# A change to a kernel

A Trainium2 kernel in raw Bass. Each change is traced through the code before it is run; then its result is given, and at the end why.

## The inputs

From the reference program:

~~~python
kernel_name = 'mk_seq_postln_d1_jaxref_r8_15bff9'
_drawn_inputs = setup_inputs
def setup_inputs(seed: int=0):
    np.random.seed(seed)
    _w = jnp.asarray
    def _L0_attn_setup():
        import jax, jax.numpy as jnp
        import numpy as np
        B, S, E, H = (2, 256, 128, 16)
        D = E // H
        key = jax.random.key(seed)
        k1, k2, k3 = jax.random.split(key, 3)
        x = jax.random.normal(k1, (B, S, E), dtype=jnp.float32)
        lim_qkv = np.sqrt(6.0 / (E + 3 * E)).astype(np.float32)
        lim_out = np.sqrt(6.0 / (E + E)).astype(np.float32)
        w_qkv = jax.random.uniform(k2, (E, 3 * E), jnp.float32, -lim_qkv, lim_qkv)
        w_out = jax.random.uniform(k3, (E, E), jnp.float32, -lim_out, lim_out)
        return {'x': x, 'w_qkv': w_qkv, 'w_out': w_out}
    _L0_attn_in = _L0_attn_setup()
    def _L0_ffn_setup():
        import jax, jax.numpy as jnp
        import numpy as np
        B, S = (4, 256)
        D_MODEL, D_FF, N_EXPERTS, TOP_K = (128, 512, 8, 2)
        T = B * S
        CAPACITY_FACTOR, MIN_CAP = (1.25, 4)
        CAP = max(int(CAPACITY_FACTOR * (T * TOP_K / N_EXPERTS)), MIN_CAP)
        key = jax.random.key(seed)
        ks = jax.random.split(key, 6)
        def w(k, shape, fan):
            return jax.random.normal(k, shape, jnp.float32) * fan ** (-0.5)
        return {'x': jax.random.normal(ks[0], (B, S, D_MODEL), jnp.float32), 'Wr': w(ks[1], (D_MODEL, N_EXPERTS), D_MODEL), 'W1': w(ks[2], (N_EXPERTS, D_MODEL, D_FF), D_MODEL), 'b1': jnp.zeros((N_EXPERTS, D_FF), jnp.float32), 'W2': w(ks[3], (N_EXPERTS, D_FF, D_MODEL), D_FF), 'b2': jnp.zeros((N_EXPERTS, D_MODEL), jnp.float32), 'fw1': w(ks[4], (D_MODEL, D_FF), D_MODEL), 'fb1': jnp.zeros((D_FF,), jnp.float32), 'fw2': w(ks[5], (D_FF, D_MODEL), D_FF), 'fb2': jnp.zeros((D_MODEL,), jnp.float32)}
    _L0_ffn_in = _L0_ffn_setup()
    _d = {'L0_attn_x': _L0_attn_in['x'], 'L0_attn_w_qkv': _L0_attn_in['w_qkv'], 'L0_attn_w_out': _L0_attn_in['w_out'], 'L0_ffn_Wr': _L0_ffn_in['Wr'], 'L0_ffn_W1': _L0_ffn_in['W1'], 'L0_ffn_b1': _L0_ffn_in['b1'], 'L0_ffn_W2': _L0_ffn_in['W2'], 'L0_ffn_b2': _L0_ffn_in['b2'], 'L0_ffn_fw1': _L0_ffn_in['fw1'], 'L0_ffn_fb1': _L0_ffn_in['fb1'], 'L0_ffn_fw2': _L0_ffn_in['fw2'], 'L0_ffn_fb2': _L0_ffn_in['fb2']}
    _x0 = _d['L0_attn_x']
    _d['L0_attn_x'] = jax.random.normal(jax.random.fold_in(jax.random.key(seed), 1), (16, 512, 128), dtype=_x0.dtype)
    del _x0
    return _d
def setup_inputs(seed=0):
    import zlib
    import numpy as np
    out = dict(_drawn_inputs(seed))
    spreads = {'L0_ffn_b1': (0.0, 0.46),
     'L0_ffn_b2': (0.0, 0.316),
     'L0_ffn_fb1': (0.0, 0.1),
     'L0_ffn_fb2': (0.0, 0.1)}
    factors = {}
    for name, (base, spread) in spreads.items():
        noise = np.random.default_rng([zlib.crc32(name.encode()), seed]).standard_normal(out[name].shape)
        drawn = base * np.exp(spread * noise) if base else spread * noise
        out[name] = jnp.asarray(drawn.astype(out[name].dtype))
    for name, factor in factors.items():
        out[name] = (out[name] * factor).astype(out[name].dtype)
    return out
~~~

## The kernel

This version passes the check below. Parts that the changes do not touch are left out, as marked.

~~~python
from contextlib import ExitStack
import concourse.bass as bass
from concourse import mybir
F32 = mybir.dt.float32
BF16 = mybir.dt.bfloat16
U32 = mybir.dt.uint32
ALU = mybir.AluOpType
ACT = mybir.ActivationFunctionType
AX = mybir.AxisListType
P = 128
BATCH, S, E = 16, 512, 128
H = 16
D = E // H
ST = S // P
SCALE = 1.0 / float(D) ** 0.5
PARTS = 3
QK_ROWS = PARTS * PARTS * D
ROWS = QK_ROWS + PARTS
HALF = H // 2
GROUP = 4
NG = H // GROUP
VW = 32
BANKS = 3
TILES_B = H * ST
ORDER = (((0,), (0,)), ((1,), (1, 2)), ((2, 3), (3,)))
UNITS = NG * ST
EPS = 1e-5
def attention(nc, ctx, block, x_dram, wqkv_dram, wout_dram, ident_dram, z, moments):
    def sb(name, shape, dt):
        return ctx.enter_context(nc.sbuf_tensor(name, shape, dt))
    def ps(name, shape):
        return ctx.enter_context(nc.psum_tensor(name, shape, F32))
    def sem(name):
        return ctx.enter_context(nc.semaphore(name))
    parts_dram = nc.dram_tensor("qk_parts", [2, 2, PARTS, D, H, S], BF16, kind="Internal").ap()
# ... lines 36 to 88 left out
    TASK = {0: "max1", 1: "norm3", 2: "xT", 3: "outT", 4: "proj", 5: "norm0", 6: "q", 7: "k", 8: "v",
            9: "norm1", 10: "max0", 13: "norm2"}
    PRO = 8
    def before_bank(n):
        return n - BANKS + 1 if n >= BANKS else n - (TILES_B - 1) % BANKS if n == 0 else n - BANKS
    def has(task, b):
        if b is None:
            return True
        if task in ("norm3", "outT", "proj"):
            return b > 0
        if task in ("xT", "q", "k"):
            return b < BATCH - 2
        if task in ("max0", "v"):
            return b < BATCH - 1
        return True
    def tasks_before(b, known, u):
        n = sum(1 for v in TASK if v < u and has(TASK[v], known))
        if known is None or known >= 1:
            late = 0
            if known is not None and known == BATCH - 1:
                late = 3
            return 12 * b + 5 - late + n
        return PRO + n
    def batches(engine, body):
        for b in (0, 1):
            body(b, b % 2, b)
        with engine.Fori(1, BATCH // 2 - 1) as i:
            for c in (0, 1):
                body(2 * i + c, c, None)
        for b in (BATCH - 2, BATCH - 1):
            body(b, b % 2, b)
# ... lines 120 to 128 left out
        def parts_to_dram(b, c):
            sp.wait_ge(parts_done, 2 * b + 2)
            for qk in range(2):
                for n in range(PARTS):
                    sp.dma_start(parts_dram[c, qk, n].rearrange("d h s -> h d s"),
                                 part[qk][:, n, :]).then_inc(parts_out, 16)
        def stack_load(b, c, half):
            sp.wait_ge(parts_out, 96 * b + 96)
            hs = slice(half * HALF, (half + 1) * HALF)
            for n in range(PARTS):
                rows = slice(n * PARTS * D, (n + 1) * PARTS * D)
                for r in range(PARTS):
                    sub = slice((n * PARTS + r) * D, (n * PARTS + r + 1) * D)
                    sp.dma_start(q_stack[c][sub, hs, :], parts_dram[c, 0, n, :, hs, :]).then_inc(stack_in[c][half], 16)
                sp.dma_start(k_stack[c][rows, hs, :],
                             parts_dram[c, 1].rearrange("n d h s -> (n d) h s")[:, hs, :]).then_inc(stack_in[c][half], 16)
        def rows(b, c, half):
            sp.wait_ge(mpart3, 2 * b + half + 1)
            for n in range(PARTS):
                sp.dma_start(q_stack[c][QK_ROWS + n:QK_ROWS + n + 1, half * HALF:(half + 1) * HALF, :],
                               max_part[half][:, n, :]).then_inc(mrow_in[half], 16)
# ... lines 150 to 155 left out
        def body(b, c, known):
            rows(b, c, 1)
            if known is None or known < BATCH - 2:
                sp.dma_start(x_stage[c][:, :, :], x_tok[b + 2]).then_inc(load_x[c], 16)
                parts_to_dram(b + 2, c)
                sp.wait_ge(scores_b, TILES_B * b + TILES_B // 2)
                stack_load(b + 2, c, 0)
            if known is None or known < BATCH - 1:
                rows(b + 1, 1 - c, 0)
            if known is None or known < BATCH - 2:
                sp.wait_ge(scores_b, TILES_B * b + TILES_B)
                stack_load(b + 2, c, 1)
        batches(sp, body)
    @block.gpsimd
    def _(pool):
        for n, tile in enumerate([k_stack[0][64:P, :, :], k_stack[1][64:P, :, :],
                                  v_ones[0][:, :, :, :], v_ones[1][:, :, :, :]]):
            nc.gpsimd.memset(tile, 1.0).then_inc(ones_set, 1)
            pool.wait_ge(ones_set, n + 1)
        def split(b, qk):
            n = 2 * b + qk
            pool.wait_ge(part2_done, n + 1)
            nc.gpsimd.tensor_tensor(part[qk][:, 2, :], rest[qk][:, :], part[qk][:, 1, :],
                                    ALU.subtract).then_inc(parts_done, 1)
        for b in (0, 1):
            for qk in (0, 1):
                split(b, qk)
        def body(b, c, known):
            if known is None or known < BATCH - 2:
                for qk in (0, 1):
                    split(b + 2, qk)
# ... lines 187 to 189 left out
        def misc_turn(count):
            pe.wait_ge(misc_rd, count)
        def t_xT(b, c, count):
            if isinstance(b, int):
                pe.wait_ge(load_x[c], 16 * (b // 2) + 16)
            else:
                pe.wait_ge(load_x[c], 8 * (b - c) + 16)
            misc_turn(count)
            for t in range(ST):
                last = nc.tensor.transpose(misc_ps[:, t * P:(t + 1) * P], x_stage[c][:, t, :], ident[:, :])
            last.then_inc(misc_wr, 1)
        def t_qk(b, c, count, qk):
            misc_turn(count)
            nc.tensor.matmul(misc_ps[:, :], w_qkv[:, qk * E:(qk + 1) * E], xT[c][:, :],
                             start=True, stop=True).then_inc(misc_wr, 1)
        def t_v(b, c, count):
            misc_turn(count)
            for t in range(ST):
                last = nc.tensor.matmul(misc_ps[:, t * P:(t + 1) * P], xT[c][:, t * P:(t + 1) * P],
                                        w_qkv[:, 2 * E:3 * E], start=True, stop=True)
            last.then_inc(misc_wr, 1)
        def t_max(b, half, count):
            pe.wait_ge(max_done, 64 * b + 32 * half + 32)
            misc_turn(count)
            nc.tensor.transpose(misc_ps[0:HALF * ST, 0:P], neg_max[half][:, :, :].rearrange("p h t -> p (h t)"),
                                ident[:, :]).then_inc(misc_wr, 1)
        def t_norm(b, g, count):
            pe.wait_ge(raw_done, NG * b + g + 1)
            misc_turn(count)
            for t in range(ST):
                last = nc.tensor.transpose(misc_ps[:, t * P:(t + 1) * P], out_raw[g % 2][:, t * P:(t + 1) * P],
                                           ident[:, :])
            last.then_inc(misc_wr, 1)
        def t_outT(b, c, count):
            misc_turn(count)
            for t in range(ST):
                last = nc.tensor.transpose(misc_ps[:, t * P:(t + 1) * P],
                                           out_tok[c][:, t, :, :].rearrange("p h d -> p (h d)"), ident[:, :])
            last.then_inc(misc_wr, 1)
        def t_proj(b, count):
            misc_turn(count)
            for t in range(ST):
                last = nc.tensor.matmul(misc_ps[:, t * P:(t + 1) * P], outT[:, t * P:(t + 1) * P], w_out[:, :],
                                        start=True, stop=True)
            last.then_inc(misc_wr, 1)
        def score_max(b, c, h, tiles=range(ST)):
            if h % HALF == 0 and 0 in tiles:
                pe.wait_ge(stack_in[c][h // HALF], 96 * (b - c) + 192)
            for t in tiles:
                n = ST * h + t
                if not isinstance(b, int) or b > 0 or n >= BANKS:
                    pe.wait_ge(max_done, TILES_B * b + before_bank(n))
                nc.tensor.matmul(max_ps[:, n % BANKS, :], q_stack[c][0:QK_ROWS, h, t * P:(t + 1) * P],
                                 k_stack[c][0:QK_ROWS, h, :], start=True, stop=True).then_inc(scores_a, 1)
        def score_exp(b, c, u, heads):
            g, t = u // ST, u % ST
            if u % (UNITS // 2) == 0 and 0 in heads:
                pe.wait_ge(mrow_in[u // (UNITS // 2)], 48 * b + 48)
            for j in heads:
                h = g * GROUP + j
                n = GROUP * u + j
                if not isinstance(b, int) or b > 0 or n >= BANKS:
                    pe.wait_ge(exp_done, TILES_B * b + before_bank(n))
                nc.tensor.matmul(exp_ps[:, n % BANKS, :], k_stack[c][0:ROWS, h, t * P:(t + 1) * P],
                                 q_stack[c][0:ROWS, h, :], start=True, stop=True).then_inc(scores_b, 1)
        def pv(b, v_slot, u):
            g, t = u // ST, u % ST
            pe.wait_ge(exp_done, TILES_B * b + GROUP * u + GROUP)
            if t == 0 and (not isinstance(b, int) or (b, g) != (0, 0)):
                pe.wait_ge(raw_done, NG * b + g)
            for j in range(GROUP):
                mm = nc.tensor.matmul(pv_ps[VW * j:VW * (j + 1), :], v_ones[v_slot][:, t, g * GROUP + j, :],
                                      probs[u % 2][:, j, :], start=(t == 0), stop=(t == ST - 1))
            mm.then_inc(pv_done, 1)
# ... lines 264 to 317 left out
        def exps(b, u):
            if not isinstance(b, int) or 16 * b + u >= 2:
                act.wait_ge(pv_done, 16 * b + u - 1)
            for j in range(GROUP):
                n = GROUP * u + j
                act.wait_ge(scores_b, TILES_B * b + n + 1)
                nc.scalar.activation(probs[u % 2][:, j, :], exp_ps[:, n % BANKS, :], ACT.Exp,
                                     scale=SCALE).then_inc(exp_done, 1)
        def e_xT(b, c, count):
            act.wait_ge(misc_wr, count + 1)
            nc.scalar.copy(xT[c][:, :], misc_ps[:, :]).then_inc(misc_rd, 1)
        def e_part1(b, count, qk):
            act.wait_ge(misc_wr, count + 1)
            if not isinstance(b, int) or b >= 1:
                act.wait_ge(parts_out, 96 * b)
            nc.scalar.copy(part[qk][:, 0, :], misc_ps[:, :]).then_inc(part1_done, 1)
        def e_part2(b, count, qk):
            act.wait_ge(misc_rd, count + 1)
            nc.scalar.copy(part[qk][:, 1, :], rest[qk][:, :]).then_inc(part2_done, 1)
        def e_v(b, c, count):
            act.wait_ge(misc_wr, count + 1)
            nc.scalar.copy(v_ones[c][:, :, :, 0:D], misc_ps[:, :].rearrange("p (t h d) -> p t h d", t=ST, h=H)
                           ).then_inc(misc_rd, 1)
        def e_max(b, half, count):
            act.wait_ge(misc_wr, count + 1)
            if not isinstance(b, int) or b >= 1:
                act.wait_ge(mrow_in[half], 48 * b)
            nc.scalar.copy(max_part[half][:, 0, :], misc_ps[0:HALF * ST, 0:P]).then_inc(mpart1, 1)
        def e_outT(b, count):
            act.wait_ge(misc_wr, count + 1)
            nc.scalar.copy(outT[:, :], misc_ps[:, :]).then_inc(misc_rd, 1)
        def e_raw(b, g, count):
            act.wait_ge(pv_done, 16 * b + 4 * g + 4)
            act.wait_ge(misc_wr, count)
            nc.scalar.copy(out_raw[g % 2][:, :], pv_ps[:, :]).then_inc(raw_done, 1)
# ... lines 353 to 394 left out
    def _(dve):
        def maxima(b, h):
            for t in range(ST):
                dve.wait_ge(scores_a, 64 * b + 4 * h + t + 1)
                if h % HALF == 0 and t == 0 and (not isinstance(b, int) or b >= 1):
                    dve.wait_ge(mpart1, 2 * b - 1 + h // HALF)
                nc.vector.tensor_reduce(neg_max[h // HALF][:, h % HALF, t:t + 1], max_ps[:, (ST * h + t) % BANKS, :], AX.X, ALU.max,
                                        negate=True).then_inc(max_done, 1)
        def d_rest1(b, qk):
            n = 2 * b + qk
            dve.wait_ge(part1_done, n + 1)
            if not isinstance(b, int) or b >= 1:
                dve.wait_ge(parts_done, n - 1)
            nc.vector.tensor_tensor(rest[qk][:, :], misc_ps[:, :], part[qk][:, 0, :], ALU.subtract
                                    ).then_inc(misc_rd, 1)
        def d_max(b, half, count):
            n = 2 * b + half
            dve.wait_ge(mpart1, n + 1)
            mp, mr = max_part[half], max_rest[half]
            nc.vector.tensor_tensor(mr[:, 0, :], misc_ps[0:HALF * ST, 0:P], mp[:, 0, :], ALU.subtract).then_inc(misc_rd, 1)
            dve.wait_ge(misc_rd, count + 1)
            nc.vector.tensor_copy(mp[:, 1, :], mr[:, 0, :]).then_inc(mpart2, 1)
            dve.wait_ge(mpart2, n + 1)
            nc.vector.tensor_tensor(mp[:, 2, :], mr[:, 0, :], mp[:, 1, :], ALU.subtract).then_inc(mpart3, 1)
        def d_norm(b, c, g, count):
            n = NG * b + g
            dve.wait_ge(misc_wr, count + 1)
            view = misc_ps[:, :].rearrange("p (t j w) -> p t j w", t=ST, w=VW)
            nc.vector.reciprocal(inv_den[:, :, :], view[:, :, :, D]).then_inc(inv_done, 1)
            dve.wait_ge(inv_done, n + 1)
            nc.vector.tensor_tensor(out_tok[c][:, :, g * GROUP:(g + 1) * GROUP, :], view[:, :, :, 0:D],
                                    inv_den[:, :, :].unsqueeze(3).to_broadcast([P, ST, GROUP, D]), ALU.mult
                                    ).then_inc(misc_rd, 1)
        def d_z(b, count):
# ... lines 429 to 436 left out
            dve.wait_ge(stats_done, b + 1)
            nc.vector.tensor_scalar(zb, z_stage[:, :, :], 1.0, None, ALU.mult).then_inc(z_kept, 1)
            for t in range(ST):
                last = nc.vector.bn_aggr(tile_moments[:, t, :], tile_stats[:, t, :])
            last.then_inc(aggr_done, 1)
            dve.wait_ge(aggr_done, b + 1)
            nc.vector.tensor_tensor(moments[:, bass.ds(b * ST, ST), :], tile_moments[:, :, :], eps_col[:, :, :],
                                    ALU.add).then_inc(moments_kept, 1)
        nc.vector.memset(eps_col[:, :, 0:1], 0.0)
        nc.vector.memset(eps_col[:, :, 1:2], EPS)
# ... lines 447 to 479 left out
TILES = BATCH * S // P
CHUNKS = BATCH
WAYS = 4
GROUPS = CHUNKS // WAYS
TOK = BATCH * S
FF, EXP, CAP = 512, 8, 320
FC = FF // P
ET = -(-CAP // P)
ET_ROWS = [min(P, CAP - t * P) for t in range(ET)]
FULL = CAP // P
SLOT_TILES = EXP * ET
NOWHERE = 4096.0
ONE_HOT = 16
NHOT = 2 * TILES // ONE_HOT
NV = 6
RANK0 = GROUPS
HOT0 = 9
HOT_END = HOT0 + NHOT // 2 + 1
def feed_forward(nc, ctx, block, w, z, moments, out_dram):
    def sb(name, shape, dt=F32):
        return ctx.enter_context(nc.sbuf_tensor(name, shape, dt))
    def ps(name, shape):
        return ctx.enter_context(nc.psum_tensor(name, shape, F32))
    def sem(name):
        return ctx.enter_context(nc.semaphore(name))
    x1_rows = nc.dram_tensor("x1_rows", [TOK, E], F32, kind="Internal").ap()
    sum_rows = nc.dram_tensor("sum_rows", [TOK + ET * P, E], F32, kind="Internal").ap()
# ... lines 507 to 511 left out
    fb2 = sb("fb2_sb", [P, E])
    w1 = sb("w1_sb", [P, EXP, FF])
    w2 = sb("w2_sb", [P, EXP, FC, E])
    b1 = sb("b1_sb", [P, EXP, FC])
    b2 = sb("b2_sb", [P, EXP, E])
# ... lines 517 to 519 left out
    slot_lo = sb("slot_lo", [P, P])
    slot_hi = sb("slot_hi", [P, SLOT_TILES])
    spare = sb("spare", [P, SLOT_TILES])
    upto = sb("upto", [P, P], BF16)
    ones = sb("ones_bf", [P, P], BF16)
    zero = sb("f_zero", [P, E])
    rstd = sb("rstd", [P, TILES])
    std = sb("std", [P, TILES])
    x1T = sb("x1T", [P, CHUNKS, S])
    hidden = [sb(f"hidden{i}", [P, FC, S]) for i in range(2)]
    y_fb = sb("y_fb", [P, TILES, E])
    gathered = sb("gathered", [P, SLOT_TILES, E])
    gatheredT = sb("gatheredT", [P, SLOT_TILES, P])
    logits = sb("logits", [P, TILES, EXP])
    r8 = [sb(f"r8_{i}", [P, TILES, EXP]) for i in range(4)]
    zc, oh1, oh2, slot_of = r8
    cand = logits
    r1 = [sb(f"r1_{i}", [P, TILES]) for i in range(12)]
    m1, e2, s1, s2, sum8, den, free, elig, before, keep, a1, a2 = r1
    zeros = sb("zeros", [P, TILES])
    over = sb("over", [P, TILES])
    elig_b = sb("elig_b", [P, TILES], BF16)
    before_b = sb("before_b", [P, TILES], BF16)
    slot_u = sb("slot_u", [P, TILES], U32)
    part_u = sb("part_u", [P, TILES], U32)
    slot_c = sb("slot_c", [P, TILES])
    hi_c = [sb(f"hi_c{i}", [P, TILES]) for i in range(2)]
    lo_c = [sb(f"lo_c{i}", [P, TILES]) for i in range(2)]
    learn = [sb(f"learn{i}", [P, TILES, NV - 1], BF16) for i in range(2)]
    flat = gathered[:, :, :].rearrange("p t e -> p (t e)").bitcast(BF16)
    one_lo = [flat[:, ONE_HOT * P * i:ONE_HOT * P * (i + 1)].rearrange("p (j s) -> p j s", j=ONE_HOT) for i in range(2)]
    flat = gatheredT[:, :, :].rearrange("p t e -> p (t e)").bitcast(BF16)
    hot_w = ONE_HOT * SLOT_TILES * NV
    one_hi = [flat[:, hot_w * i:hot_w * (i + 1)].rearrange("p (j s v) -> p j s v", j=ONE_HOT, v=NV) for i in range(2)]
    logitT = gathered[:, 0:ST, :].rearrange("p t e -> p (t e)")
    found = sb("found", [P, SLOT_TILES, NV])
    dest = sb("dest", [P, SLOT_TILES])
    slot_w = sb("slot_w", [P, SLOT_TILES])
    tmp_s = sb("tmp_s", [P, SLOT_TILES])
    from_row = sb("from_row", [P, SLOT_TILES], U32)
    to_row = sb("to_row", [P, SLOT_TILES], U32)
    sums, result = z, y_fb
    stats2 = sb("stats2", [P, TILES, 6])
    shift2 = sb("shift2", [P, TILES])
    eps_col = sb("f_eps", [P, 1])
    tr_ps = ps("tr_ps", [P, S])
# ... lines 566 to 589 left out
    y_wr = sem("y_wr")
    y_rd = sem("y_rd")
    fb_done = sem("fb_done")
    elig_done = sem("elig_done")
    rank_wr = sem("rank_wr")
    hot_done = sem("hot_done")
    hot_used = sem("hot_used")
    rows_done = sem("rows_done")
    gather_in = [sem(f"gather_in{e}") for e in range(EXP)]
    zc_done = sem("zc_done")
    logit_e = sem("logit_e")
    sum_ready = sem("sum_ready")
    sum_out = sem("sum_out")
# ... lines 603 to 614 left out
    def by_chunk(rows):
        return rows.rearrange("(c t p) e -> c p t e", p=P, t=ST)
# ... lines 617 to 619 left out
    N_ROUTE, N_FB, N_CONST, N_EXP = 2 * 16, 4 * 16, 6 * 16, 4 * 16
    def chunk_tiles(k):
        return bass.ds(k * ST, ST)
    @block.sync
    def _(sp):
# ... lines 625 to 646 left out
        with sp.Fori(0, CHUNKS) as k:
            sp.wait_ge(sum_ready, k + 1)
            sp.dma_start(sum_view[k], z[:, chunk_tiles(k), :]).then_inc(sum_out, 16)
        sp.wait_ge(scatter_out, 16 * SLOT_TILES)
        for k in range(CHUNKS):
            sp.dma_start(sums[:, chunk_tiles(k), :], sums_view[k]).then_inc(sum_load[k], 16)
# ... lines 653 to 658 left out
    def _(pool):
        nc.gpsimd.memset(w_r[:, :], 0.0).then_inc(consts, 1)
        nc.gpsimd.memset(ones[:, :], 1.0).then_inc(consts, 1)
        nc.gpsimd.memset(zero[:, :], 0.0).then_inc(consts, 1)
        def add_fb2(k):
            pool.wait_ge(y_rd, k + 1)
            yb = y_fb[:, chunk_tiles(k), :]
            nc.gpsimd.tensor_tensor(yb, yb, fb2[:, :].unsqueeze(1).to_broadcast([P, ST, E]), ALU.add
                                    ).then_inc(fb_done, 1)
        def gather(e):
            for t in range(ET):
                n = ET_ROWS[t]
                s = e * ET + t
                pool.indirect_dma_start(out=gathered[0:n, s, :], out_offset=None, in_=x1_rows,
                                        in_offset=bass.IndirectOffsetOnAxis(ap=from_row[0:n, s:s + 1], axis=0)
                                        ).then_inc(gather_in[e], 16)
        def scatter(e):
            pool.wait_ge(weighed, e + 1)
            if e > 0:
                pool.wait_ge(scatter_out, 16 * ET * e)
            for t in range(ET):
                n = ET_ROWS[t]
                s = e * ET + t
                pool.indirect_dma_start(out=sum_rows, out_offset=bass.IndirectOffsetOnAxis(ap=to_row[0:n, s:s + 1], axis=0),
                                        in_=gathered[0:n, s, :], in_offset=None,
                                        compute_op=ALU.add).then_inc(scatter_out, 16)
        pool.wait_ge(ld_fb, N_FB)
        with pool.Fori(0, HOT_END) as k:
            add_fb2(k)
        pool.wait_ge(rows_done, 1)
        pool.wait_ge(x1_out, 16 * CHUNKS)
        for e in range(EXP):
            gather(e)
            if e % 2 == 1 and HOT_END + e // 2 < CHUNKS:
                add_fb2(HOT_END + e // 2)
        pool.wait_ge(sum_out, 16 * CHUNKS)
        pool.wait_ge(spare_out, 16 * ET)
        for e in range(EXP):
            scatter(e)
        for k in range(CHUNKS):
            pool.wait_ge(shift2_done, k + 1)
            tile = k * ST + ST - 1
            nc.gpsimd.tensor_scalar(result[:, tile, :], sums[:, tile, :], rstd[:, tile:tile + 1], shift2[:, tile:tile + 1],
                                    ALU.mult, ALU.add).then_inc(out_ready2, 1)
    @block.tensor
    def _(pe):
        pe.wait_ge(ld_route, N_ROUTE)
        def ranks(e):
            pe.wait_ge(elig_done, e + 1)
            nc.tensor.matmul(rank_ps[:, 0:TILES], upto[:, :], elig_b[:, :], start=True, stop=False)
            nc.tensor.matmul(rank_ps[:, 0:TILES], ones[:, :], before_b[:, :], start=False, stop=True).then_inc(rank_wr, 1)
        def hots(n):
            pe.wait_ge(hot_done, n + 1)
            for j in range(ONE_HOT):
                mm = nc.tensor.matmul(hot_ps, one_lo[n % 2][:, j, :], one_hi[n % 2][:, j, :, :].rearrange("p t v -> p (t v)"),
                                      start=(n == 0 and j == 0), stop=(n == NHOT - 1 and j == ONE_HOT - 1))
            mm.then_inc(hot_used, 1)
        def layer1(k, half):
            for f in range(half * FC // 2, (half + 1) * FC // 2):
                if k > 0:
                    pe.wait_ge(h_rd, FC * (k - 1) + f + 1)
                nc.tensor.matmul(h_ps[:, f, :], fw1[:, f * P:(f + 1) * P], x1T[:, k, :],
                                 start=True, stop=True).then_inc(h_wr, 1)
        def layer2(k, half):
            if half == 0:
                pe.wait_ge(h_rd, FC * k + FC)
                if k > 0:
                    pe.wait_ge(y_rd, k)
            for t in range(half * ST // 2, (half + 1) * ST // 2):
                for f in range(FC):
                    mm = nc.tensor.matmul(y_ps[:, t * P:(t + 1) * P], hidden[k % 2][:, f, t * P:(t + 1) * P], fw2[:, f, :],
                                          start=(f == 0), stop=(f == FC - 1))
            if half == 1:
                mm.then_inc(y_wr, 1)
        def chunk_T(k):
            pe.wait_ge(x1_ready, k + 1)
            if k > 0:
                pe.wait_ge(tr_rd, k)
            for t in range(ST):
                mm = nc.tensor.transpose(tr_ps[:, t * P:(t + 1) * P], z[:, k * ST + t, :], ident[:, :])
            mm.then_inc(tr_wr, 1)
        def router(g):
            pe.wait_ge(tr_rd, g * WAYS + WAYS)
            for j in range(WAYS):
                mm = nc.tensor.matmul(logit_ps[VW * j:VW * (j + 1), :], w_r[:, :], x1T[:, g * WAYS + j, :],
                                      start=True, stop=True)
            mm.then_inc(lt_wr, 1)
        def back(g):
            pe.wait_ge(lt_kept, g + 1)
            if g > 0:
                pe.wait_ge(lg_kept, g)
            for t in range(ST):
                mm = nc.tensor.transpose(rank_ps[:, t * P:(t + 1) * P], logitT[:, t * P:(t + 1) * P], ident[:, :])
            mm.then_inc(lg_wr, 1)
# ... lines 753 to 768 left out
        for half in (0, 1):
            layer1(GROUPS, half)
        back(GROUPS - 1)
        for half in (0, 1):
            layer2(GROUPS - 1, half)
        pe.wait_ge(consts, 2)
        pe.wait_ge(lg_kept, GROUPS)
        for k in range(GROUPS, CHUNKS):
            for half in range(4):
                if half >= 2:
                    layer2(k, half - 2)
                elif k + 1 < CHUNKS:
                    layer1(k + 1, half)
                if half % 2 == 1 and RANK0 <= k < RANK0 + EXP // 2:
                    ranks((k - RANK0) * 2 + half // 2)
                n = 2 * (k - HOT0) + (half - 3) // 2
                if half % 2 == 1 and 0 <= n < NHOT:
                    hots(n)
        def rows_T(e):
            pe.wait_ge(gather_in[e], 16 * ET)
            if e >= 2:
                pe.wait_ge(tr_rd, CHUNKS + e - 1)
            for t in range(ET):
                n = ET_ROWS[t]
                mm = nc.tensor.transpose(tr_b[e % 2][:, t * P:t * P + n], gathered[0:n, e * ET + t, :], ident[0:n, 0:n])
            mm.then_inc(tr_wr, 1)
        def expert2(e):
            pe.wait_ge(h_rd, FC * (CHUNKS + e) + FC)
            if e >= 2:
                pe.wait_ge(weighed, e - 1)
            elif e == 0:
                pe.wait_ge(y_rd, CHUNKS)
            for t in range(ET):
                n = ET_ROWS[t]
                for f in range(FC):
                    mm = nc.tensor.matmul(y_e[e % 2][0:n, t * P:(t + 1) * P], hidden[e % 2][:, f, t * P:t * P + n],
                                          w2[:, e, f, :], start=(f == 0), stop=(f == FC - 1))
            mm.then_inc(y_wr, 1)
# ... lines 807 to 821 left out
    def _(act):
        nc.scalar.activation(std[:, :], moments[:, :, 1], ACT.Sqrt).then_inc(std_done, 1)
        def keep_x1T(k):
            act.wait_ge(tr_wr, k + 1)
            nc.scalar.copy(x1T[:, k, :], tr_ps[:, :]).then_inc(tr_rd, 1)
        def keep_router(g):
            act.wait_ge(lt_wr, g + 1)
            nc.scalar.copy(logitT, logit_ps[:, :]).then_inc(lt_kept, 1)
        def keep_logits(g):
            act.wait_ge(lg_wr, g + 1)
            nc.scalar.copy(logits[:, g * WAYS * ST:(g + 1) * WAYS * ST, :].rearrange("p (j t) e -> p t j e", t=ST),
                           rank_ps[:, :].rearrange("p (t j x) -> p t j x", t=ST, x=VW)[:, :, :, 0:EXP]).then_inc(lg_kept, 1)
        def gelus(k, width, bias, tiles=range(FC)):
            for f in tiles:
                act.wait_ge(h_wr, FC * k + f + 1)
                if f == 0 and k >= 2:
                    act.wait_ge(y_wr, k - 1)
                nc.scalar.activation(hidden[k % 2][:, f, 0:width], h_ps[:, f, 0:width], ACT.Gelu,
                                     bias=bias[:, f:f + 1]).then_inc(h_rd, 1)
        def keep_y(k):
            act.wait_ge(y_wr, k + 1)
            nc.scalar.copy(y_fb[:, chunk_tiles(k), :], y_ps[:, :].rearrange("p (t e) -> p t e", t=ST)
                           ).then_inc(y_rd, 1)
        for g in range(GROUPS):
# ... lines 846 to 857 left out
            keep_router(g)
        gelus(GROUPS, S, fb1)
        keep_logits(GROUPS - 1)
        keep_y(GROUPS - 1)
        for k in range(GROUPS + 1, CHUNKS):
            gelus(k, S, fb1)
            keep_y(k - 1)
            if k == RANK0 + 2:
                act.wait_ge(zc_done, 1)
                nc.scalar.activation(cand[:, :, :], zc[:, :, :], ACT.Exp).then_inc(logit_e, 1)
                nc.scalar.activation(e2[:, :], e2[:, :], ACT.Exp).then_inc(logit_e, 1)
        keep_y(CHUNKS - 1)
        def keep_T(e):
            act.wait_ge(tr_wr, CHUNKS + e + 1)
            nc.scalar.copy(gatheredT[:, e * ET:(e + 1) * ET, :].rearrange("p t e -> p (t e)")[:, 0:CAP],
                           tr_b[e % 2][:, 0:CAP]).then_inc(tr_rd, 1)
        act.wait_ge(ld_exp, N_EXP)
        keep_T(0)
        for e in range(EXP):
            if e + 1 < EXP:
                keep_T(e + 1)
            gelus(CHUNKS + e, CAP, b1[:, e, :])
        def normalise(k):
            act.wait_ge(shift2_done, k + 1)
            for tile in range(k * ST, k * ST + ST - 1):
                last = nc.scalar.activation(result[:, tile, :], sums[:, tile, :], ACT.Identity,
                                            scale=rstd[:, tile:tile + 1], bias=shift2[:, tile:tile + 1])
            last.then_inc(out_ready, 1)
        for k in range(CHUNKS):
            ts = slice(k * ST, (k + 1) * ST)
            act.wait_ge(aggr2_done, k + 1)
            nc.scalar.activation(std[:, ts], moments[:, ts, 1], ACT.Sqrt, bias=eps_col[:, 0:1]).then_inc(std2_done, 1)
            if k > 0:
                normalise(k - 1)
        normalise(CHUNKS - 1)
    @block.vector
    def _(dve):
        done = [0]
        def step(ins):
            done[0] += 1
            ins.then_inc(v, 1)
            dve.wait_ge(v, done[0])
        def each(col, n=EXP):
            return col.unsqueeze(2).to_broadcast([P, TILES, n])
        vec = nc.vector
        dve.wait_ge(std_done, 1)
        step(vec.reciprocal(rstd[:, :], std[:, :]))
        with dve.Fori(0, CHUNKS) as k:
            for t in range(ST):
                tile = bass.ds(k * ST + t, 1)
                row = z[:, tile, :].rearrange("p a e -> p (a e)")
                last = vec.tensor_scalar(row, row, moments[:, tile, 0:1].rearrange("p a e -> p (a e)"), rstd[:, tile],
                                         ALU.subtract, ALU.mult)
            last.then_inc(x1_ready, 1)
        dve.wait_ge(ld_const, N_CONST)
        vec.tensor_copy(upto[:, :], upto_f[:, :])
        for c in (0, 1):
            step(vec.tensor_copy(learn[c][:, :, 0:2], token_f[:, :, :]))
        vec.memset(eps_col[:, :], EPS)
        vec.memset(zeros[:, :], 0.0)
        step(vec.memset(free[:, :], 1.0))
        dve.wait_ge(lg_kept, GROUPS)
        wide = order[:, :].unsqueeze(1).to_broadcast([P, TILES, EXP])
        step(vec.tensor_reduce(m1[:, :], logits[:, :, :], AX.X, ALU.max))
# ... lines 922 to 926 left out
        step(vec.scalar_tensor_tensor(slot_of[:, :, :], oh1[:, :, :], -1000.0, zc[:, :, :], ALU.mult, ALU.add))
        step(vec.tensor_reduce(e2[:, :], slot_of[:, :, :], AX.X, ALU.max))
        step(vec.tensor_tensor(cand[:, :, :], slot_of[:, :, :], each(e2[:, :]), ALU.is_equal))
        step(vec.tensor_tensor(cand[:, :, :], cand[:, :, :], wide, ALU.mult))
        step(vec.tensor_reduce(m1[:, :], cand[:, :, :], AX.X, ALU.max))
        step(vec.tensor_tensor(oh2[:, :, :], cand[:, :, :], each(m1[:, :]), ALU.is_equal))
        dve.sem_inc(zc_done, 1)
        for e in range(EXP):
            step(vec.tensor_tensor(elig[:, :], oh1[:, :, e], oh2[:, :, e], ALU.add))
            step(vec.tensor_tensor(elig[:, :], elig[:, :], free[:, :], ALU.mult))
            vec.tensor_copy(elig_b[:, :], elig[:, :])
            step(vec.tensor_tensor_scan(before[:, :], elig[:, :], zeros[:, :], 0.0, ALU.add, ALU.add))
            vec.tensor_tensor(before_b[:, :], before[:, :], elig[:, :], ALU.subtract).then_inc(elig_done, 1)
            dve.wait_ge(rank_wr, e + 1)
            step(vec.scalar_tensor_tensor(keep[:, :], rank_ps[:, 0:TILES], float(CAP), elig[:, :], ALU.is_le, ALU.mult))
            vec.scalar_tensor_tensor(slot_of[:, :, e], rank_ps[:, 0:TILES], float(e * ET * P), keep[:, :], ALU.add, ALU.mult)
            step(vec.tensor_tensor(elig[:, :], elig[:, :], keep[:, :], ALU.subtract))
            step(vec.tensor_tensor(free[:, :], free[:, :], elig[:, :], ALU.subtract))
        step(vec.tensor_scalar(over[:, :], free[:, :], -1.0, 1.0, ALU.mult, ALU.add))
        dve.wait_ge(logit_e, 2)
        step(vec.tensor_reduce(sum8[:, :], cand[:, :, :], AX.X, ALU.add))
        step(vec.reciprocal(s1[:, :], sum8[:, :]))
        step(vec.tensor_tensor(s2[:, :], s1[:, :], e2[:, :], ALU.mult))
        step(vec.tensor_tensor(den[:, :], s1[:, :], s2[:, :], ALU.add))
        step(vec.tensor_scalar(den[:, :], den[:, :], 1e-9, None, ALU.max))
        step(vec.reciprocal(den[:, :], den[:, :]))
        step(vec.tensor_tensor(den[:, :], den[:, :], free[:, :], ALU.mult))
        for c, (oh, s_) in enumerate(((oh1, s1), (oh2, s2))):
            step(vec.tensor_tensor(s_[:, :], s_[:, :], den[:, :], ALU.mult))
            for i in range(PARTS):
                step(vec.tensor_copy(learn[c][:, :, 2 + i], s_[:, :]))
                if i < PARTS - 1:
                    step(vec.tensor_tensor(s_[:, :], s_[:, :], learn[c][:, :, 2 + i], ALU.subtract))
            step(vec.tensor_tensor(zc[:, :, :], slot_of[:, :, :], oh[:, :, :], ALU.mult))
            step(vec.tensor_reduce(slot_c[:, :], zc[:, :, :], AX.X, ALU.add))
            step(vec.tensor_scalar(elig[:, :], slot_c[:, :], 0.0, None, ALU.is_gt))
            step(vec.scalar_tensor_tensor(elig[:, :], elig[:, :], -NOWHERE - 1.0, slot_c[:, :], ALU.mult, ALU.add))
            step(vec.tensor_scalar(elig[:, :], elig[:, :], NOWHERE, None, ALU.add))
            step(vec.tensor_copy(slot_u[:, :], elig[:, :]))
            step(vec.tensor_scalar(part_u[:, :], slot_u[:, :], P - 1, None, ALU.bitwise_and))
            step(vec.tensor_copy(lo_c[c][:, :], part_u[:, :]))
            step(vec.tensor_scalar(part_u[:, :], slot_u[:, :], P.bit_length() - 1, None, ALU.logical_shift_right))
            step(vec.tensor_copy(hi_c[c][:, :], part_u[:, :]))
        def add_fb(k):
            dve.wait_ge(fb_done, k + 1)
            for t in range(ST):
                tile = z[:, bass.ds(k * ST + t, 1), :].rearrange("p a e -> p (a e)")
                yt = y_fb[:, bass.ds(k * ST + t, 1), :].rearrange("p a e -> p (a e)")
                last = vec.scalar_tensor_tensor(tile, yt, over[:, bass.ds(k * ST + t, 1)], tile, ALU.mult, ALU.add)
            last.then_inc(sum_ready, 1)
        for n in range(NHOT):
            c, t0 = n // (NHOT // 2), n % (NHOT // 2) * ONE_HOT
            ts = slice(t0, t0 + ONE_HOT)
            if n >= 2:
                dve.wait_ge(hot_used, n - 1)
            lo = lo_c[c][:, ts].unsqueeze(2).to_broadcast([P, ONE_HOT, P])
            vec.tensor_tensor(one_lo[n % 2], lo, slot_lo[:, :].unsqueeze(1).to_broadcast([P, ONE_HOT, P]), ALU.is_equal)
            hot = one_hi[n % 2]
            hi = hi_c[c][:, ts].unsqueeze(2).to_broadcast([P, ONE_HOT, SLOT_TILES])
            step(vec.tensor_tensor(hot[:, :, :, 0], hi,
                                   slot_hi[:, :].unsqueeze(1).to_broadcast([P, ONE_HOT, SLOT_TILES]), ALU.is_equal))
            vec.tensor_tensor(hot[:, :, :, 1:NV], hot[:, :, :, 0:1].to_broadcast([P, ONE_HOT, SLOT_TILES, NV - 1]),
                              learn[c][:, ts, :].unsqueeze(2).to_broadcast([P, ONE_HOT, SLOT_TILES, NV - 1]),
                              ALU.mult).then_inc(hot_done, 1)
        dve.wait_ge(hot_used, NHOT)
        step(vec.tensor_copy(found[:, :, :], hot_ps.rearrange("p (t v) -> p t v", v=NV)))
        step(vec.scalar_tensor_tensor(dest[:, :], found[:, :, 1], float(P), found[:, :, 2], ALU.mult, ALU.add))
        vec.tensor_copy(from_row[:, :], dest[:, :])
        step(vec.tensor_tensor(tmp_s[:, :], found[:, :, 0], spare[:, :], ALU.mult))
        step(vec.tensor_tensor(tmp_s[:, :], spare[:, :], tmp_s[:, :], ALU.subtract))
        step(vec.tensor_tensor(tmp_s[:, :], tmp_s[:, :], dest[:, :], ALU.add))
        step(vec.tensor_copy(to_row[:, :], tmp_s[:, :]))
        step(vec.tensor_tensor(slot_w[:, :], found[:, :, 4], found[:, :, 5], ALU.add))
        vec.tensor_tensor(slot_w[:, :], slot_w[:, :], found[:, :, 3], ALU.add).then_inc(rows_done, 1)
        dve.wait_ge(x1_out, 16 * CHUNKS)
        with dve.Fori(0, CHUNKS) as k:
            add_fb(k)
        dve.wait_ge(rows_done, 1)
        dve.wait_ge(ld_exp, N_EXP)
        for e in range(EXP):
            dve.wait_ge(y_wr, CHUNKS + e + 1)
            y = y_e[e % 2][:, :].rearrange("p (t e) -> p t e", e=E)
# ... lines 1009 to 1017 left out
        def invert(k):
            ts = slice(k * ST, (k + 1) * ST)
            dve.wait_ge(std2_done, k + 1)
            vec.reciprocal(rstd[:, ts], std[:, ts]).then_inc(rstd2_done, 1)
        def shift(k):
            ts = slice(k * ST, (k + 1) * ST)
            dve.wait_ge(rstd2_done, k + 1)
            vec.scalar_tensor_tensor(shift2[:, ts], moments[:, ts, 0], -1.0, rstd[:, ts], ALU.mult, ALU.mult
                                     ).then_inc(shift2_done, 1)
# ... lines 1027 to 1041 left out
def program(nc, x, w_qkv, w_out, w, out):
    with nc.sbuf_tensor("z", [P, TILES, E], F32) as z, nc.sbuf_tensor("moments", [P, TILES, 2], F32) as moments:
        with ExitStack() as ctx:
            block = ctx.enter_context(nc.Block())
            nc.disable_value_cache = True
            attention(nc, ctx, block, x, w_qkv, w_out, w["ident"], z, moments)
            nc.disable_value_cache = False
        with ExitStack() as ctx:
            block = ctx.enter_context(nc.Block())
            feed_forward(nc, ctx, block, w, z, moments, out)
_INPUTS = ["L0_attn_x", "L0_attn_w_qkv", "L0_attn_w_out", "L0_ffn_Wr", "L0_ffn_W1", "L0_ffn_W2", "L0_ffn_fw1",
           "L0_ffn_fw2", "L0_ffn_fb2"]
def kernel(**inputs):
# ... lines 1055 to 1063 left out
    arrays["order"] = np.tile(np.arange(EXP, 0, -1, dtype=np.float32), (P, 1))
    arrays["slot_lo"] = np.tile(np.arange(P, dtype=np.float32), (P, 1))
    arrays["slot_hi"] = np.tile(np.arange(SLOT_TILES, dtype=np.float32), (P, 1))
# ... lines 1067 to 1073 left out
    aps = {name: nc.dram_tensor("in_" + name, a.shape, mybir.dt.from_np(a.dtype), kind="ExternalInput").ap()
           for name, a in arrays.items()}
    out = nc.dram_tensor("out_0", (BATCH, S, E), F32, kind="ExternalOutput").ap()
# ... lines 1077 to 1081 left out
~~~

## The check

Each version is built for the chip and then run in the instruction-level simulator with its race detector on. The run must end, and the outputs must be finite and agree with the reference within bounds. A version can fail by a data race, a semaphore race, a deadlock, NaN or inf, wrong values, a read of memory that it has not written, or a refusal by the build. The simulator fills memory that was never written with NaN and refuses most reads of bytes that still belong to an earlier tile.

## Change 1, to the kernel above

~~~diff
--- before.py
+++ after.py
@@ -492,9 +492,9 @@
 ONE_HOT = 16
 NHOT = 2 * TILES // ONE_HOT
 NV = 6
-RANK0 = GROUPS
-HOT0 = 9
-HOT_END = HOT0 + NHOT // 2 + 1
+RANK0 = 4 * GROUPS + 3
+HOT0 = 4 * (GROUPS + 6) + 1
+BIASED = (HOT0 - 1) // 4 - 1
 def feed_forward(nc, ctx, block, w, z, moments, out_dram):
     def sb(name, shape, dt=F32):
         return ctx.enter_context(nc.sbuf_tensor(name, shape, dt))
@@ -534,18 +534,15 @@
     r8 = [sb(f"r8_{i}", [P, TILES, EXP]) for i in range(4)]
     zc, oh1, oh2, slot_of = r8
     cand = logits
-    r1 = [sb(f"r1_{i}", [P, TILES]) for i in range(12)]
-    m1, e2, s1, s2, sum8, den, free, elig, before, keep, a1, a2 = r1
+    m1, e2, sum8, den, free, elig, before, keep = (sb(f"r1_{i}", [P, TILES]) for i in range(8))
     zeros = sb("zeros", [P, TILES])
     over = sb("over", [P, TILES])
     elig_b = sb("elig_b", [P, TILES], BF16)
     before_b = sb("before_b", [P, TILES], BF16)
-    slot_u = sb("slot_u", [P, TILES], U32)
-    part_u = sb("part_u", [P, TILES], U32)
-    slot_c = sb("slot_c", [P, TILES])
-    hi_c = [sb(f"hi_c{i}", [P, TILES]) for i in range(2)]
-    lo_c = [sb(f"lo_c{i}", [P, TILES]) for i in range(2)]
-    learn = [sb(f"learn{i}", [P, TILES, NV - 1], BF16) for i in range(2)]
+    score, slot_c, taken, hi_c, lo_c = (sb(name, [P, 2, TILES]) for name in ("score", "slot_c", "taken", "hi_c", "lo_c"))
+    slot_u, lo_u, hi_u = (sb(name, [P, 2, TILES], U32) for name in ("slot_u", "lo_u", "hi_u"))
+    parts = sb("parts", [P, 2, TILES, NV - 1], BF16)
+    learn = [parts[:, c] for c in range(2)]
     flat = gathered[:, :, :].rearrange("p t e -> p (t e)").bitcast(BF16)
     one_lo = [flat[:, ONE_HOT * P * i:ONE_HOT * P * (i + 1)].rearrange("p (j s) -> p j s", j=ONE_HOT) for i in range(2)]
     flat = gatheredT[:, :, :].rearrange("p t e -> p (t e)").bitcast(BF16)
@@ -593,6 +590,8 @@
     elig_done = sem("elig_done")
     rank_wr = sem("rank_wr")
     hot_done = sem("hot_done")
+    hi_done = sem("hi_done")
+    hot_w_done = sem("hot_w_done")
     hot_used = sem("hot_used")
     rows_done = sem("rows_done")
     gather_in = [sem(f"gather_in{e}") for e in range(EXP)]
@@ -683,14 +682,24 @@
                                         in_=gathered[0:n, s, :], in_offset=None,
                                         compute_op=ALU.add).then_inc(scatter_out, 16)
         pool.wait_ge(ld_fb, N_FB)
-        with pool.Fori(0, HOT_END) as k:
+        with pool.Fori(0, BIASED) as k:
             add_fb2(k)
+        for n in range(NHOT):
+            c, t0 = n // (NHOT // 2), n % (NHOT // 2) * ONE_HOT
+            pool.wait_ge(hi_done, n + 1)
+            hot = one_hi[n % 2]
+            nc.gpsimd.tensor_tensor(hot[:, :, :, 3:NV], hot[:, :, :, 0:1].to_broadcast([P, ONE_HOT, SLOT_TILES, PARTS]),
+                                    learn[c][:, t0:t0 + ONE_HOT, 2:].unsqueeze(2).to_broadcast([P, ONE_HOT, SLOT_TILES, PARTS]),
+                                    ALU.mult).then_inc(hot_w_done, 1)
+            if n % 2 == 1:
+                add_fb2(BIASED + n // 2)
         pool.wait_ge(rows_done, 1)
         pool.wait_ge(x1_out, 16 * CHUNKS)
         for e in range(EXP):
             gather(e)
-            if e % 2 == 1 and HOT_END + e // 2 < CHUNKS:
-                add_fb2(HOT_END + e // 2)
+            k = BIASED + NHOT // 2 + e // 2
+            if e % 2 == 1 and k < CHUNKS:
+                add_fb2(k)
         pool.wait_ge(sum_out, 16 * CHUNKS)
         pool.wait_ge(spare_out, 16 * ET)
         for e in range(EXP):
@@ -709,6 +718,7 @@
             nc.tensor.matmul(rank_ps[:, 0:TILES], ones[:, :], before_b[:, :], start=False, stop=True).then_inc(rank_wr, 1)
         def hots(n):
             pe.wait_ge(hot_done, n + 1)
+            pe.wait_ge(hot_w_done, n + 1)
             for j in range(ONE_HOT):
                 mm = nc.tensor.matmul(hot_ps, one_lo[n % 2][:, j, :], one_hi[n % 2][:, j, :, :].rearrange("p t v -> p (t v)"),
                                       start=(n == 0 and j == 0), stop=(n == NHOT - 1 and j == ONE_HOT - 1))
@@ -779,11 +789,11 @@
                     layer2(k, half - 2)
                 elif k + 1 < CHUNKS:
                     layer1(k + 1, half)
-                if half % 2 == 1 and RANK0 <= k < RANK0 + EXP // 2:
-                    ranks((k - RANK0) * 2 + half // 2)
-                n = 2 * (k - HOT0) + (half - 3) // 2
-                if half % 2 == 1 and 0 <= n < NHOT:
-                    hots(n)
+                at = 4 * k + half
+                if at in range(RANK0, RANK0 + 2 * EXP, 2):
+                    ranks((at - RANK0) // 2)
+                if at in range(HOT0, HOT0 + 2 * NHOT, 2):
+                    hots((at - HOT0) // 2)
         def rows_T(e):
             pe.wait_ge(gather_in[e], 16 * ET)
             if e >= 2:
@@ -899,6 +909,8 @@
             dve.wait_ge(v, done[0])
         def each(col, n=EXP):
             return col.unsqueeze(2).to_broadcast([P, TILES, n])
+        def both(col):
+            return col[:, :].unsqueeze(1).to_broadcast([P, 2, TILES])
         vec = nc.vector
         dve.wait_ge(std_done, 1)
         step(vec.reciprocal(rstd[:, :], std[:, :]))
@@ -942,31 +954,34 @@
             vec.scalar_tensor_tensor(slot_of[:, :, e], rank_ps[:, 0:TILES], float(e * ET * P), keep[:, :], ALU.add, ALU.mult)
             step(vec.tensor_tensor(elig[:, :], elig[:, :], keep[:, :], ALU.subtract))
             step(vec.tensor_tensor(free[:, :], free[:, :], elig[:, :], ALU.subtract))
-        step(vec.tensor_scalar(over[:, :], free[:, :], -1.0, 1.0, ALU.mult, ALU.add))
-        dve.wait_ge(logit_e, 2)
-        step(vec.tensor_reduce(sum8[:, :], cand[:, :, :], AX.X, ALU.add))
-        step(vec.reciprocal(s1[:, :], sum8[:, :]))
-        step(vec.tensor_tensor(s2[:, :], s1[:, :], e2[:, :], ALU.mult))
-        step(vec.tensor_tensor(den[:, :], s1[:, :], s2[:, :], ALU.add))
-        step(vec.tensor_scalar(den[:, :], den[:, :], 1e-9, None, ALU.max))
-        step(vec.reciprocal(den[:, :], den[:, :]))
-        step(vec.tensor_tensor(den[:, :], den[:, :], free[:, :], ALU.mult))
-        for c, (oh, s_) in enumerate(((oh1, s1), (oh2, s2))):
-            step(vec.tensor_tensor(s_[:, :], s_[:, :], den[:, :], ALU.mult))
-            for i in range(PARTS):
-                step(vec.tensor_copy(learn[c][:, :, 2 + i], s_[:, :]))
-                if i < PARTS - 1:
-                    step(vec.tensor_tensor(s_[:, :], s_[:, :], learn[c][:, :, 2 + i], ALU.subtract))
-            step(vec.tensor_tensor(zc[:, :, :], slot_of[:, :, :], oh[:, :, :], ALU.mult))
-            step(vec.tensor_reduce(slot_c[:, :], zc[:, :, :], AX.X, ALU.add))
-            step(vec.tensor_scalar(elig[:, :], slot_c[:, :], 0.0, None, ALU.is_gt))
-            step(vec.scalar_tensor_tensor(elig[:, :], elig[:, :], -NOWHERE - 1.0, slot_c[:, :], ALU.mult, ALU.add))
-            step(vec.tensor_scalar(elig[:, :], elig[:, :], NOWHERE, None, ALU.add))
-            step(vec.tensor_copy(slot_u[:, :], elig[:, :]))
-            step(vec.tensor_scalar(part_u[:, :], slot_u[:, :], P - 1, None, ALU.bitwise_and))
-            step(vec.tensor_copy(lo_c[c][:, :], part_u[:, :]))
-            step(vec.tensor_scalar(part_u[:, :], slot_u[:, :], P.bit_length() - 1, None, ALU.logical_shift_right))
-            step(vec.tensor_copy(hi_c[c][:, :], part_u[:, :]))
+            if e == EXP // 2:
+                dve.wait_ge(logit_e, 2)
+                step(vec.tensor_reduce(sum8[:, :], cand[:, :, :], AX.X, ALU.add))
+                step(vec.reciprocal(score[:, 0, :], sum8[:, :]))
+                step(vec.tensor_tensor(score[:, 1, :], score[:, 0, :], e2[:, :], ALU.mult))
+                step(vec.tensor_tensor(den[:, :], score[:, 0, :], score[:, 1, :], ALU.add))
+                step(vec.tensor_scalar(den[:, :], den[:, :], 1e-9, None, ALU.max))
+                step(vec.reciprocal(den[:, :], den[:, :]))
+                step(vec.tensor_tensor(score[:, :, :], score[:, :, :], both(den), ALU.mult))
+        vec.tensor_scalar(over[:, :], free[:, :], -1.0, 1.0, ALU.mult, ALU.add)
+        vec.tensor_tensor(score[:, :, :], score[:, :, :], both(free), ALU.mult)
+        vec.tensor_tensor(zc[:, :, :], slot_of[:, :, :], oh1[:, :, :], ALU.mult)
+        step(vec.tensor_tensor(oh2[:, :, :], slot_of[:, :, :], oh2[:, :, :], ALU.mult))
+        vec.tensor_reduce(slot_c[:, 0, :], zc[:, :, :], AX.X, ALU.add)
+        vec.tensor_reduce(slot_c[:, 1, :], oh2[:, :, :], AX.X, ALU.add)
+        step(vec.tensor_copy(parts[:, :, :, 2], score[:, :, :]))
+        step(vec.tensor_tensor(score[:, :, :], score[:, :, :], parts[:, :, :, 2], ALU.subtract))
+        vec.tensor_scalar(taken[:, :, :], slot_c[:, :, :], 0.0, None, ALU.is_gt)
+        step(vec.tensor_copy(parts[:, :, :, 3], score[:, :, :]))
+        vec.tensor_tensor(score[:, :, :], score[:, :, :], parts[:, :, :, 3], ALU.subtract)
+        step(vec.scalar_tensor_tensor(taken[:, :, :], taken[:, :, :], -NOWHERE - 1.0, slot_c[:, :, :], ALU.mult, ALU.add))
+        vec.tensor_copy(parts[:, :, :, 4], score[:, :, :])
+        step(vec.tensor_scalar(taken[:, :, :], taken[:, :, :], NOWHERE, None, ALU.add))
+        step(vec.tensor_copy(slot_u[:, :, :], taken[:, :, :]))
+        vec.tensor_scalar(lo_u[:, :, :], slot_u[:, :, :], P - 1, None, ALU.bitwise_and)
+        step(vec.tensor_scalar(hi_u[:, :, :], slot_u[:, :, :], P.bit_length() - 1, None, ALU.logical_shift_right))
+        vec.tensor_copy(lo_c[:, :, :], lo_u[:, :, :])
+        step(vec.tensor_copy(hi_c[:, :, :], hi_u[:, :, :]))
         def add_fb(k):
             dve.wait_ge(fb_done, k + 1)
             for t in range(ST):
@@ -979,14 +994,15 @@
             ts = slice(t0, t0 + ONE_HOT)
             if n >= 2:
                 dve.wait_ge(hot_used, n - 1)
-            lo = lo_c[c][:, ts].unsqueeze(2).to_broadcast([P, ONE_HOT, P])
+            lo = lo_c[:, c, ts].unsqueeze(2).to_broadcast([P, ONE_HOT, P])
+            hot = one_hi[n % 2]
+            hi = hi_c[:, c, ts].unsqueeze(2).to_broadcast([P, ONE_HOT, SLOT_TILES])
+            vec.tensor_tensor(hot[:, :, :, 0], hi, slot_hi[:, :].unsqueeze(1).to_broadcast([P, ONE_HOT, SLOT_TILES]),
+                              ALU.is_equal).then_inc(hi_done, 1)
             vec.tensor_tensor(one_lo[n % 2], lo, slot_lo[:, :].unsqueeze(1).to_broadcast([P, ONE_HOT, P]), ALU.is_equal)
-            hot = one_hi[n % 2]
-            hi = hi_c[c][:, ts].unsqueeze(2).to_broadcast([P, ONE_HOT, SLOT_TILES])
-            step(vec.tensor_tensor(hot[:, :, :, 0], hi,
-                                   slot_hi[:, :].unsqueeze(1).to_broadcast([P, ONE_HOT, SLOT_TILES]), ALU.is_equal))
-            vec.tensor_tensor(hot[:, :, :, 1:NV], hot[:, :, :, 0:1].to_broadcast([P, ONE_HOT, SLOT_TILES, NV - 1]),
-                              learn[c][:, ts, :].unsqueeze(2).to_broadcast([P, ONE_HOT, SLOT_TILES, NV - 1]),
+            dve.wait_ge(hi_done, n + 1)
+            vec.tensor_tensor(hot[:, :, :, 1:3], hot[:, :, :, 0:1].to_broadcast([P, ONE_HOT, SLOT_TILES, 2]),
+                              learn[c][:, ts, 0:2].unsqueeze(2).to_broadcast([P, ONE_HOT, SLOT_TILES, 2]),
                               ALU.mult).then_inc(hot_done, 1)
         dve.wait_ge(hot_used, NHOT)
         step(vec.tensor_copy(found[:, :, :], hot_ps.rearrange("p (t v) -> p t v", v=NV)))
~~~

### Trace

1. Hunks in order.
- Constants: `RANK0` goes from `GROUPS` to `4 * GROUPS + 3`, `HOT0` to `4 * (GROUPS + 6) + 1`. `HOT_END` goes and `BIASED` comes.
- Buffers: `s1`, `s2`, `a1`, `a2`, `part_u` go. `score`, `taken`, `lo_u`, `hi_u` and `parts` come. `slot_c`, `hi_c`, `lo_c` become `[P, 2, TILES]`, and `learn` becomes two views of `parts`.
- Semaphores: `hi_done`, `hot_w_done` are added.
- Pool: `Fori(0, BIASED)`, then eight multiplies into `one_hi[n % 2]` columns 3:6, interleaved with `add_fb2`. The tail indices of `add_fb2` change.
- Tensor: `hots` also waits on `hot_w_done`. `ranks` and `hots` are placed by `at = 4 * k + half`.
- Vector: the weight chain moves into the expert loop at `e == EXP // 2`. The slot chain is batched over both choices, and the one-hot loop is reordered.
- The Scalar block has no hunk. The line offset is +10 both before it (779 to 789) and after it (899 to 909), so its length is unchanged too.

2. Constants by hand. BATCH = 16, CHUNKS = 16, GROUPS = 4, TILES = 64, EXP = 8, ET = 3, SLOT_TILES = 24, NHOT = 128 // 16 = 8. New: RANK0 = 19, HOT0 = 41, BIASED = 40 // 4 - 1 = 9. Old: RANK0 = 4, HOT0 = 9, HOT_END = 14.

3. Buffers. The old columns are 12 + 2 + 1 + 4 = 19 of 256 bytes, or 4864. The new ones are 8 of 256 plus 8 of 512, or 6144. `parts` has the 1280 bytes of the old two `learn`. Growth is 1280 bytes per partition, and the total cannot be formed from the printed lines. No printed line still uses `s1`, `s2`, `a1`, `a2` or `part_u`.

4. Are `parts` columns 0 and 1 written? `step(vec.tensor_copy(learn[c][:, :, 0:2], token_f[:, :, :]))` writes both views, since `learn[c]` is `parts[:, c]`. Columns 2, 3, 4 are written by the three copies from `score`. All five have a writer before the one-hot loop.

5. Tensor placement. `at` runs from 16 (k = 4, half 0) to 63. `ranks` falls at 19, 21, ..., 33, which is eight calls with e = 0..7. `hots` falls at 41, 43, ..., 55, eight calls with n = 0..7. Every call happens once.

6. Can Pool and Tensor block each other? Pool runs `add_fb2(0..8)`, needing `y_rd` 9. `layer2(9)` ends at `at` = 39, before `hots(0)` at 41. After n = 1 Pool does `add_fb2(9)`, which needs `y_rd` 10 from that same `layer2(9)`. `hots(2)` at 45 needs `hot_w_done` 3, reached after it. After n = 3 comes `add_fb2(10)`, needing `layer2(10)` at 43, before `hots(4)` at 49. After n = 5 `add_fb2(11)` needs `layer2(11)` at 47, before `hots(6)` at 53. After n = 7 `add_fb2(12)` needs `layer2(12)` at 51. The tail runs k = 13, 14, 15 and stops at 16. No cycle there.

7. Is the shared one-hot tile ordered? Vector writes column 0 with `hi_done`, having waited `hot_used >= n - 1` for n >= 2. Pool waits `hi_done >= n + 1` before reading column 0 and writing 3:6. Vector writes 1:3 after its own `dve.wait_ge(hi_done, n + 1)`. These are disjoint bytes, and Tensor waits for both `hot_done` and `hot_w_done`. Closed. The operands are SBUF bf16, legal for GpSimd, which lacks PSUM.

8. Vector chain without a wait after every write. The Trainium skill's page on VectorE says that a same-engine read after write needs a semaphore or an intervening op. `zc` is written, then `step(oh2)`, then both reduces read. Both `slot_c` halves precede `step(copy parts 2)`, after which `taken` reads them. `taken` precedes `step(copy parts 3)`, then is read. `score` minus part 3 precedes the `taken` step, then part 4 is copied. `lo_u` precedes the `hi_u` step, then `lo_c` is copied. Each reader stands behind a waited later instruction. `oh2` is overwritten only after its last use in the expert loop. Closed.

9. The moved wait: at e = 4 Vector executes `dve.wait_ge(logit_e, 2)`. Who increments `logit_e`? The two activations in the Scalar block, `nc.scalar.activation(cand..., ACT.Exp).then_inc(logit_e, 1)` and the one on `e2`. They stand under `if k == RANK0 + 2:` inside `for k in range(GROUPS + 1, CHUNKS)`.

10. Run that loop: k = 5, 6, ..., 15. In the passing code RANK0 + 2 = 6 is met on the second trip. Now RANK0 + 2 = 21. The first trip compares 5, a middle trip 10, the last 15, and none equals 21. The branch is never emitted, as it is a Python condition at trace time. `logit_e` stays 0.

11. Could another printed line raise `logit_e`? None does. `dve.sem_inc(zc_done, 1)` raises only the other semaphore. The left-out Scalar lines are outside this branch, and two increments there would duplicate those that the passing wait of 2 already counted.

12. What follows. Vector passes e = 0..3, then e = 4 up to the `free` step, and stops at `logit_e >= 2`. `elig_done` has reached 5. Tensor does `ranks(4)` at `at` = 27 and at 29 waits in `ranks(5)` for `elig_done >= 6`, for ever. Scalar runs out of `h_wr`. Pool stalls on `y_rd` inside the nine-trip loop, since `layer2(7)` at 30 and 31 is behind the stuck `ranks(5)`. Sync waits for `sum_ready`. Nothing can move.

13. Does something fail before that? `rank_ps` is reused by `ranks(e + 1)` only after `elig_done` e + 2, which Vector raises after its stepped reads of round e. `cand` and `e2` are not touched by Vector between `zc_done` and the stuck wait. No earlier race or uninitialised read appears.

14. Weighing. The one-hot split and batched chain hold. The rescaled `RANK0` silently drops the Scalar exponentials, which is certain on every schedule. The wait at e = 4 should never be met, so the forecast is a hang.

Verdict before the run: it deadlocks (chance of passing: 3 in 100).

### Result

The version deadlocked.

~~~text
DeadlockException: Deadlock detected!
simulate(): machine quiescent with 22 timeline(s) still parked — deadlock:
  core 0 I-11149: parked on SemWait { wait: SyncWait { sync_type: semaphore, id: 151, ant_name: Some("elig_done"), wait_mode: sem_ge_imm, wait_value: Some(6), wait_reg: None }, receive_overhead_ns: 29 }
  core 0 I-11887: parked on SemWait { wait: SyncWait { sync_type: semaphore, id: 148, ant_name: Some("y_wr"), wait_mode: sem_ge_imm, wait_value: Some(8), wait_reg: None }, receive_overhead_ns: 8 }
  core 0 I-12357: parked on SemWait { wait: SyncWait { sync_type: semaphore, id: 167, ant_name: Some("logit_e"), wait_mode: sem_ge_imm, wait_value: Some(2), wait_reg: None }, receive_overhead_ns: 7 }
[cut]
~~~

## Trying a fix

Steps 9, 10 and 12 found this: Vector is parked on `logit_e` 2, Tensor on `elig_done` 6. Scalar, though, is parked on `y_wr` 8, in `keep_y(7)`, not on `h_wr`. The message is cut. `if k == RANK0 + 2:` must count in chunks, hence `RANK0 // 4`.

~~~diff
--- before.py
+++ after.py
@@ -873,5 +873,5 @@
             gelus(k, S, fb1)
             keep_y(k - 1)
-            if k == RANK0 + 2:
+            if k == RANK0 // 4 + 2:
                 act.wait_ge(zc_done, 1)
                 nc.scalar.activation(cand[:, :, :], zc[:, :, :], ACT.Exp).then_inc(logit_e, 1)
~~~

`RANK0 // 4 + 2` is 6, so the branch is emitted after `keep_y(5)`. That needs `layer2(5)`, ending at `at` = 23, before `ranks(5)` at 29, and `zc_done` needs only the four `lg_kept` counts. Vector can then pass e = 4. The remaining risk lies in what the hang hid: the batched slot chain and the one-hot columns split between Pool and Vector. Their waits and indices hold on recount, which outweighs the doubt about left-out lines. Chance of passing: 88 in 100.

The patched version passed the check.

The run confirms the patch: it passes, so nothing the deadlock hid fails in the simulator. It was not run on a chip. The patch cures the fault by emitting both activations again, on the trip k = 6 as before the change; it gives up no part of the change, and no printed line shows another place to mend. The forecast's "`zc_done` needs only the four `lg_kept` counts" is false: Vector also passes `dve.wait_ge(std_done, 1)` and `dve.wait_ge(ld_const, N_CONST)` first.

## Why change 1 failed

The rule comes from the code: a wait needs its increments to be emitted, and a Python condition that is never true emits none. Before the change, `RANK0 = GROUPS` protected the lines, since the placement and Scalar's test both counted in chunks. A chip would be harmed too: the increments are absent from the program, so by the code it would hang (not run).

The trace in hindsight. The forecast was right. Step 10 decided it, with step 9 naming the wait.

Step 12 is false in "Scalar runs out of `h_wr`". `layer1(8, 1)` is issued at `at` = 29 before `ranks(5)`, so `h_wr` reaches 36 and `gelus(8)` finishes; the wait that holds Scalar is the one in `keep_y(7)`.

Step 13 is false in "its stepped reads of round e". Of the two `rank_ps` reads, the `slot_of` one carries no `step`; the stepped `elig` subtraction behind it closes the reuse.

Step 11 rested partly on left-out Scalar lines, and step 12's "Sync waits for `sum_ready`" passes over left-out Sync lines. The message settles step 11: `logit_e` stays below 2. The patched version keeps the one-hot split and batched chain, and its pass bears out steps 6 to 8 for the simulator.

To carry over. When a change rescales a schedule constant to another unit, look up every remaining use of that name, also in engine blocks the diff leaves alone. Evaluate each Python condition over its loop's range, and check that the increments it guards are still emitted.
